# A change to a kernel

A Trainium2 kernel in raw Bass. Each change is traced through the code before it is run; then its result is given, and at the end why.

## The inputs

From the reference program:

~~~python
kernel_name = 'mk_gnn_ffn_d2_gnn_r8_1fa3ff'
~~~

The reference program's inputs, by name, type and shape:

~~~text
x: float32 [3750, 512]
src: int32 [60000]
dst: int32 [60000]
edge_type_8: int32 [60000]
edge_weight: float32 [60000]
L0_gnn_Wfc: float32 [8, 64, 512]
L0_gnn_Wa: float32 [8, 128]
L0_gnn_w1: float32 [256, 512]
L0_gnn_b1: float32 [256]
L0_gnn_w2: float32 [512, 256]
L0_gnn_b2: float32 [512]
L0_gnn_ln_g: float32 [512]
L0_gnn_ln_b: float32 [512]
L0_ffn_gate_weight: float32 [512, 16]
L0_ffn_w1: float32 [16, 512, 512]
L0_ffn_b1: float32 [16, 512]
L0_ffn_w2: float32 [16, 512, 512]
L0_ffn_b2: float32 [16, 512]
L1_gnn_W: float32 [512, 512]
L1_gnn_a_src: float32 [8, 64]
L1_gnn_a_dst: float32 [8, 64]
L1_gnn_et_emb: float32 [8, 8]
L1_gnn_ln_gamma: float32 [512]
L1_gnn_ln_beta: float32 [512]
L1_ffn_Wr: float32 [8, 512]
L1_ffn_br: float32 [8]
L1_ffn_W1: float32 [8, 512, 256]
L1_ffn_b1: float32 [8, 256]
L1_ffn_W2: float32 [8, 256, 512]
L1_ffn_b2: float32 [8, 512]
~~~

## The kernel

This version passes the check below. Parts that the changes do not touch are left out, as marked.

~~~python
from contextlib import ExitStack
import concourse.bass as bass
from concourse import mybir
F32 = mybir.dt.float32
BF16 = mybir.dt.bfloat16
I32 = mybir.dt.int32
ALU = mybir.AluOpType
ACT = mybir.ActivationFunctionType
AX = mybir.AxisListType.X
P = 128
N = 3750
D = 512
KC = D // P
NT = -(-N // P)
NPAD = NT * P
H, DH = 8, 64
E = 60000
CH = 16
GE = 256
J = GE // P
GC = 15
CL = GC * GE
EPAD = CH * CL
NG = EPAD // GE
NGR = -(-E // GE)
SB = 2 * GE
TBLK = 5
HD = D // 2
GS = GC - 2 * TBLK
SBT = 6
LEAD = 4
DR = 5
PICKS = CH * TBLK
# ... lines 34 to 38 left out
STEPS = NGR + NT - 1
OPEN = 4
SCALE_BLOCK = 16
SCALE_RING = 64
SLOTS = 8
LOOK = NT - SLOTS
RING = LOOK + 5
WIDE = RING + 7
WIDE_FROM = 128
WIDE_GROUP = 104
HD = D // 2
GP = NG // 2
WORD = 256
PAD_DST = NPAD - 1
EPS = 1e-5
BIG = 1.0e30
TB = 3
NB = NT // TB
BT = TB * P
DFF0 = 256
# ... lines 59 to 67 left out
assert NT % TB == 0 and MT % TB == 0 and NGR < WORD and GP <= P and J == 2 and PQ * Q0 == CAP and NG >= NGR and P * CH * GC * J == EPAD
class Chain:
    def __init__(self, eng, sem):
        self.eng, self.sem, self.base, self.k, self.i, self.per = eng, sem, 0, 0, None, 0
# ... lines 72 to 90 left out
def setup(k):
    nc = k.nc
    with ExitStack() as ctx:
        sem = lambda n: nc.alloc_semaphore(name="setup_" + n)
        sb = lambda n, s, d: ctx.enter_context(nc.sbuf_tensor("setup_" + n, s, d))
# ... lines 96 to 148 left out
def normalise(k, out, t):
    return k.nc.vector.tensor_scalar(out, k.x[:, t, :], k.mv[:, t, 0:1], k.rstd[:, bass.ds(t, 1)], ALU.subtract, ALU.mult)
def front(k, name, layer, I, w_dram, a_src_dram, a_dst_dram):
    nc = k.nc
    slope = 0.01 if layer == 0 else 0.2
    with ExitStack() as ctx:
        sem = lambda n: nc.alloc_semaphore(name=name + n)
# ... lines 156 to 162 stand in the diff
        NOH = NG * J // TO
        bf_view = lambda at, n: e[:, at:at + n // 2].bitcast(BF16)
        oh_lo = bf_view(0, 2 * TO * P).rearrange("p (u t n) -> p u t n", u=2, t=TO)
        oh_hi = bf_view(TO * P, 2 * TO * NT).rearrange("p (u t n) -> p u t n", u=2, t=TO)
# ... lines 167 to 169 left out
        upper = d[:, 3 * NG * J:4 * NG * J]
        lo_hi = upper.bitcast(BF16).rearrange("p (a n) -> p a n", a=2)
        hist, first, dump, empty = (d[:, 4 * NG * J + n * NT:4 * NG * J + (n + 1) * NT] for n in range(4))
        ck, cmp, freed, steps_f = (k.alpha[:, n * STEPS:(n + 1) * STEPS] for n in range(4))
# ... lines 174 to 188 stand in the diff
        table = sb("table", [P, 3, NT, H], BF16)
        s_src, s_dst_nodes = sb("s_src", [P, NT, H], F32), sb("s_dst", [P, NT, H], F32)
        room = d[:, KC * D:]
        rest = room[:, 0:NT * H].rearrange("p (t h) -> p t h", h=H)
        by_kind = room[:, NT * H:NT * H + P].rearrange("p (c h) -> p c h", h=H)
        et = room[:, NT * H + P:NT * H + P + H]
        spare = room[:, NT * H + P + H:]
# ... lines 196 to 202 stand in the diff
        carry_sum = sb("carry_sum", [H, CH + 2], F32)
        flags = wide[:, 0:CL].bitcast(BF16).rearrange("p (a n) -> p a n", a=2)
        group_of = w[:, 0:2, 0:STEPS]
        if layer == 0:
# ... lines 207 to 215 left out
        var_ready, std_ready, hn_ready, hn_turned, hn_t_ready = (
            sem("var_ready"), sem("std_ready"), sem("hn_ready"), sem("hn_turned"), sem("hn_t_ready"))
        wa_ready, scored, s_copied, s_stored, scattered, table_ready = (
            sem("wa_ready"), sem("scored"), sem("s_copied"), sem("s_stored"), sem("scattered"), sem("table_ready"))
        z_ready, z_copied, z_stored = sem("z_ready"), sem("z_copied"), [sem(f"z_stored{u}") for u in range(2)]
        gathered = [sem(f"gathered{n}") for n in range(GS * J)]
        turned, turn_copied = sem("turned"), sem("turn_copied")
        d_loaded = [sem(f"d_loaded{r}") for r in range(DR)]
        keys_loaded, tiles_loaded = ([sem(f"{n}_loaded{u}") for u in range(2)] for n in ("keys", "tiles"))
        onehot_ready, selected, mask_done, block_done = sem("onehot_ready"), sem("selected"), sem("mask_done"), sem("block_done")
# ... lines 226 to 230 left out
        rows_loaded, columns_ready, columns_made, wide_read, flags_ready, logs_in, logs_out = (
            sem(n) for n in ("rows_loaded", "columns_ready", "columns_made", "wide_read", "flags_ready", "logs_in", "logs_out"))
# ... lines 233 to 241 left out
        MP = -(-CL // 512)
        piece = lambda m: slice(m * 512, min(CL, (m + 1) * 512))
        turns_at = TURNS_AT[layer]
        turn_order = [turns_at[m] for m in sorted(turns_at)]
        with nc.Block() as block:
            @block.sync
            def _(sp):
# ... lines 249 to 263 left out
                if layer == 0:
                    sp.dma_start(dst_i, I["dst_groups"]).then_inc(dst_loaded, 16)
                    sp.dma_start(src_i, I["src_list"].rearrange("(p n) -> p n", p=P)).then_inc(dst_loaded, 16)
                    sp.dma_start(k.src_groups[:, :], I["src_groups"]).then_inc(lists_loaded, 16)
# ... lines 268 to 273 left out
                for c in range(CH):
                    rows = slice(c * H, (c + 1) * H)
                    if layer == 0:
                        sp.dma_start(wide[rows, :].bitcast(I32), I["dst_list"][c * CL:(c + 1) * CL + 2].partition_broadcast(H)).then_inc(wide_loaded, 16)
                    else:
                        sp.dma_start(wide[rows, 0:CL], I["weight_list"][c * CL:(c + 1) * CL].partition_broadcast(H)).then_inc(wide_loaded, 16)
                        sp.dma_start(e[rows, :].bitcast(I32), I["type_list"][c * CL:(c + 1) * CL].partition_broadcast(H)).then_inc(kinds_loaded, 16)
# ... lines 281 to 284 left out
                keys, tiles = (a.rearrange("(c f) -> c f", c=CH)[:, 0:S] for a in (k.src_key, k.src_tile))
# ... lines 286 to 294 left out
                for n in range(NT):
# ... lines 296 to 303 left out
                    sp.dma_start(k.z_rows.rearrange("(t p) d -> t p d", p=P)[n], z[:, n % 2, :]).then_inc(z_stored[n % 2], 16)
# ... lines 305 to 316 left out
            def _(pool):
                def pick(i):
                    for j in range(J):
                        for c in range(CH):
                            n = (i * J + j) * CH + c
                            at = (i * J + j) * P + c * H
                            pool.indirect_dma_start(picked[:, at:at + H], None, k.src_scores[:, :],
                                                    bass.IndirectOffsetOnAxis(k.src_chunks[:, n:n + 1], 0)).then_inc(gathered[i * J + j], 16)
# ... lines 325 to 337 left out
                for n in range(NT):
                    pool.indirect_dma_start(k.first_scores[:, :], bass.IndirectOffsetOnAxis(k.first_edge[:, n:n + 1], 0),
# ... lines 340 to 345 left out
            def _(dve):
# ... lines 347 to 356 left out
                def norm(b):
                    dve.wait_ge(std_ready, b + 1)
                    chain(v.reciprocal(k.rstd[:, b * SBT:(b + 1) * SBT], std[:, b * SBT:(b + 1) * SBT]))
                    for j in range(SBT):
# ... lines 361 to 363 left out
                        normalise(k, hn[:, n % 2, :], n).then_inc(hn_ready, 1)
# ... lines 365 to 393 left out
                def make_bounds(step):
                    if step == 0:
                        dve.wait_ge(wide_loaded, 16 * CH)
                        chain(v.tensor_tensor(bounds[:, PREV, :], dst[:, 0:CL], dst[:, 1:CL + 1], ALU.is_equal))
                    elif step == 1:
                        chain(v.tensor_tensor(bounds[:, NEXT, :], dst[:, 2:CL + 2], dst[:, 1:CL + 1], ALU.is_equal))
# ... lines 400 to 456 left out
                for u in range(2):
                    dve.wait_ge(z_stored[u], 16 * (NT // 2))
# ... lines 459 to 462 left out
                for m in range(PICKS + 1):
# ... lines 464 to 472 left out
                    if m < PICKS:
# ... lines 474 to 481 left out
                    if m >= 1:
# ... lines 483 to 485 left out
                        if m >= 3:
                            dve.wait_ge(block_done, m - 2)
# ... lines 488 to 490 left out
                if layer == 0:
# ... lines 492 to 495 left out
                    v.tensor_copy(k.group_freed[:, :], freed[0:1, 0:NGR])
# ... lines 497 to 503 left out
            def _(pe):
                def turn(n):
                    pe.wait_ge(hn_ready, n + 1)
                    if n >= 2:
                        pe.wait_ge(hn_t_ready, n - 1)
                    for c in range(KC):
                        mm = nc.tensor.transpose(k.ps[n % 2][:, c * P:(c + 1) * P], hn[:, n % 2, c * P:(c + 1) * P], k.ident[:, :])
                    mm.then_inc(hn_turned, 1)
                def score(g):
                    tiles = group_tiles(g)
                    pe.wait_ge(hn_t_ready, tiles[-1] + 1)
                    if g >= 2:
                        pe.wait_ge(s_taken, g - 1)
                    for c in range(KC):
                        mm = nc.tensor.matmul(k.ps[2 + g % 2][0:2 * H, 0:len(tiles) * P], wa[:, c, :], hn_t(c, slice(tiles[0] * P, (tiles[-1] + 1) * P)),
# ... lines 519 to 550 left out
                for n in range(NT):
                    if n >= 2:
                        pe.wait_ge(z_copied, n - 1)
                    for c in range(KC):
                        mm = nc.tensor.matmul(k.ps[3 + n % 2][:, :], hn_t(c, slice(n * P, (n + 1) * P)), w[:, c, :], start=(c == 0), stop=(c == KC - 1))
# ... lines 556 to 572 left out
                def turn_block(m):
                    kind, n = turn_order[m]
                    if kind == "g":
                        for j in range(J):
                            pe.wait_ge(gathered[n * J + j], 16 * CH)
                    else:
                        pe.wait_ge(d_loaded[n % DR], (n // DR + 1) * 32)
                    if m >= 1:
                        pe.wait_ge(turn_copied, m)
                    for j in range(J):
                        block_in = picked[:, picked_at(n, j)] if kind == "g" else g_d[:, n % DR, j, :]
                        mm = nc.tensor.transpose(k.ps[0][:, j * P:(j + 1) * P], block_in, k.ident[:, :])
                    mm.then_inc(turned, 1)
                for m in range(PICKS + 1):
                    if m < PICKS:
# ... lines 588 to 597 left out
                    if m >= 1:
# ... lines 599 to 601 left out
                        nc.tensor.matmul(sums[b], k.spread[0:HT * H, at:at + P], masked[0:HT * H, (m - 1) % 2, :],
                                         start=(c == 0), stop=(c == CH - 1)).then_inc(block_done, 1)
                if layer == 0:
# ... lines 605 to 610 left out
                    mm.then_inc(columns_made, 1)
            @block.scalar
            def _(act):
# ... lines 614 to 617 left out
                def load_dst(n):
                    for j in range(J):
                        act.dma_start(g_d[:, n % DR, j, :].rearrange("p (c h) -> p c h", c=CH), first[n, j]).then_inc(d_loaded[n % DR], 16)
                def take_scores(g):
# ... lines 622 to 627 left out
                    nc.scalar.copy(s_t[:, g % 2, 0:w_], k.ps[2 + g % 2][0:2 * H, 0:w_]).then_inc(s_taken, 1)
                root(0)
                root(1)
                for n in range(NT):
                    at = slice(n * P, (n + 1) * P)
                    if n % SBT == 0 and n // SBT + 1 < NT // SBT and n > 0:
# ... lines 634 to 641 stand in the diff
                    take_scores(g)
                for n in range(NT):
                    act.wait_ge(z_ready, n + 1)
                    if n >= 2:
                        act.wait_ge(z_stored[n % 2], 16 * (n // 2))
                    elif layer == 0:
                        act.wait_ge(table_filled, 16)
                    nc.scalar.copy(z[:, n % 2, :], k.ps[3 + n % 2][:, :]).then_inc(z_copied, 1)
# ... lines 650 to 654 left out
                for m, (kind, n) in enumerate(turn_order):
                    if (kind, n) == ("d", 0):
                        act.wait_ge(scattered, 16 * NT)
                        for r in range(DR):
# ... lines 659 to 661 left out
                    nc.scalar.copy(out, k.ps[0][:, 0:GE]).then_inc(turn_copied, 1)
                    if kind == "d" and n + DR < GC:
                        load_dst(n + DR)
                for b in range(TBLK):
                    act.wait_ge(block_done, (CH - 1) * TBLK + b + 1)
                    nc.scalar.copy(e[:, b * SB:(b + 1) * SB], sums[b])
        PIECES = 5
        PW = CL // PIECES
        PT = PW // P
        av = k.alpha[:, :].rearrange("p (c g j h) -> p c g j h", c=CH, g=GC, j=J)
# ... lines 672 to 678 left out
        def take_back(copy, u):
            own = turns_of(u)
            return copy(ag[:, own.start:own.stop, :, :], k.ps[2 + u % TR][:, 0:len(own) * P].rearrange("p (n c h) -> p n c h", c=CH, h=H))
        with nc.Block() as block:
# ... lines 683 to 688 stand in the diff
                chain = Chain(dve, scan_chain)
                turns = [0]
                def scan(out, vals, backwards):
                    step = -1 if backwards else 1
                    near, far = (NEXT, TO_LAST) if backwards else (PREV, TO_FIRST)
                    chain(v.tensor_tensor_scan(out[:, ::step], bounds[:, near, ::step], vals[:, ::step], -BIG, ALU.add, ALU.max))
                    end = out[:, 0:1] if backwards else out[:, CL - 1:CL]
# ... lines 696 to 706 left out
                def scan_sum(out, vals):
                    chain(v.tensor_tensor_scan(out[:, :], flags[:, 0, :], vals[:, :], 0.0, ALU.mult, ALU.add))
                    v.tensor_scalar(cc[:, 2, 0, :], k.chunk_sel[:, 1:CH + 1], out[:, CL - 1:CL], None, ALU.mult).then_inc(to_pe, 1)
# ... lines 710 to 722 left out
                v.tensor_copy(pen[:, 0:1], bounds[:, TO_FIRST, CL - 1:CL])
# ... lines 724 to 728 left out
                if layer == 0:
                    dve.wait_ge(columns_made, 1)
# ... lines 731 to 737 left out
                if layer == 1:
                    chain(v.tensor_tensor(e[:, :], e[:, :], wide[:, 0:CL], ALU.mult))
# ... lines 740 to 751 left out
                chain(v.tensor_copy(pen[:, 2:3], flags[:, 1, CL - 1:CL]))
# ... lines 753 to 769 left out
            def _(act):
# ... lines 771 to 791 left out
                for u in range(1, TGS, 2):
                    act.wait_ge(back_pe, turns_of(u)[-1] + 1)
                    take_back(nc.scalar.copy, u).then_inc(back_act, 1)
            @block.tensor
            def _(pe):
                for n in range(5):
                    pe.wait_ge(to_pe, 2 * n + 1)
                    nc.tensor.matmul(k.ps[0][0:H, 0:2 * CH], k.head_sel[:, :], cc[:, values_of[n], :, :].rearrange("p a c -> p (a c)"),
                                     start=True, stop=True).then_inc(from_pe, 1)
                    pe.wait_ge(to_pe, 2 * n + 2)
                    shifted = carry[:, 2:CH + 2] if backwards_of[n] else (carry_sum if values_of[n] == 2 else carry)[:, 0:CH]
                    nc.tensor.matmul(k.ps[1][:, 0:CH], k.head_sel_t[:, :], shifted, start=True, stop=True).then_inc(from_pe, 1)
                for n in range(TURNS):
                    u = n // TG
                    if n % PT == 0:
                        pe.wait_ge(from_act, PIECES + n // PT + 1)
# ... lines 808 to 819 stand in the diff
        cleared, shift_ready, act_chain, std_ready, inverse_ready = (sem(n) for n in ("cleared", "shift_ready", "act_chain", "std_ready", "inverse_ready"))
# ... lines 821 to 830 stand in the diff
            return n - RING if n < WIDE_FROM else -1 if n < WIDE_FROM + WIDE - RING else n - WIDE
        def onehot_at(n):
            at = onehot_slot(n)
            return onehot[:, at, :, :] if at < RING else k.alpha[:, (at - RING) * J * P:(at - RING + 1) * J * P].rearrange("p (j n) -> p j n", j=J)
        def look(g):
# ... lines 836 to 838 left out
        with nc.Block() as block:
            @block.scalar
            def _(act):
                chain = Chain(act, act_chain)
                bank = lambda t: k.banks[:, (t + 1) % OPEN, :]
                def begin(t):
                    if layer == 0:
                        nc.scalar.copy(bank(t), k.zero_bf[:, 0:1].to_broadcast([P, D])).then_inc(zeroed, 1)
# ... lines 847 to 866 left out
                    if layer == 1:
                        moments(t)
                    if t + OPEN < NT:
                        begin(t + OPEN)
                if layer == 1:
# ... lines 872 to 885 stand in the diff
                    sp.wait_ge(summed, sp.value_load(k.group_freed[0:1, n:n + 1], min_val=1, max_val=STEPS))
                    sp.sem_inc(slot_free, 1)
            @block.vector
            def _(dve):
                v = nc.vector
                def load_scales(b):
                    g, wide = b * SCALE_BLOCK, min(SCALE_BLOCK, NGR - b * SCALE_BLOCK) * J * H
                    at = g % SCALE_RING * J * H
                    return v.tensor_copy(scales[:, at:at + wide], k.alpha[:, g * J * H:g * J * H + wide]).then_inc(scales_ready, 1)
# ... lines 895 to 905 left out
                for g in range(NGR):
# ... lines 907 to 912 left out
                    if g % SCALE_BLOCK == SCALE_BLOCK // 2 and g + SCALE_BLOCK // 2 < NGR:
                        load_scales(g // SCALE_BLOCK + 1)
                    for j in range(J):
                        dve.wait_ge(gathered[slot(g)][j], (g // SLOTS + 1) * 16)
                    z = zg[:, slot(g), :, :].rearrange("p j (h d) -> p (j h) d", h=H)
# ... lines 918 to 927 left out
            def _(pe):
# ... lines 929 to 932 left out
                def word(n):
                    x = pe.value_load(k.step_word[0:1, n:n + 1], min_val=WORD + 1, max_val=NT * WORD + NGR)
                    return nc.snap(x & (WORD - 1), [mybir.EngineType.PE], min_val=1, max_val=NGR), nc.snap(x >> 8, [mybir.EngineType.PE], min_val=1, max_val=NT)
                def places(group, tile):
                    return nc.snap(group & (SLOTS - 1), [mybir.EngineType.PE]), nc.snap(tile & (OPEN - 1), [mybir.EngineType.PE])
                group, tile = word(0)
                at, bank = places(group, tile)
                for n in range(STEPS):
# ... lines 941 to 943 left out
                    for j in range(J):
                        mm = nc.tensor.matmul(k.banks[:, bass.ds(bank, 1), :].rearrange("p a n -> p (a n)"), onehot_at(n)[:, j, :],
                                              zg[:, bass.ds(at, 1), j, :].rearrange("p a n -> p (a n)"), start=False, stop=True, skip_group_check=True)
# ... lines 947 to 950 left out
                    at, bank = places(group, tile)
# ... lines 952 to 991 left out
def finish_layer0(k, I):
    nc = k.nc
    name = "fin0_"
    with ExitStack() as ctx:
# ... lines 996 to 1008 stand in the diff
        y_t = room[:, 0:KC * BT].rearrange("p (c n) -> p c n", c=KC)
        x_t = room[:, KC * BT:2 * KC * BT].rearrange("p (c n) -> p c n", c=KC)
        h_t = room[:, 2 * KC * BT:2 * KC * BT + F * BT].rearrange("p (f n) -> p f n", f=F)
        stat = sb("stat", [P, TB, 6], F32)
# ... lines 1013 to 1022 left out
        with nc.Block() as block:
            @block.sync
            def _(sp):
                sp.dma_start(w1[:, :, :], I["L0_gnn_w1T"].rearrange("(c p) n -> p c n", p=P)).then_inc(loaded, 16)
                sp.dma_start(w2[:, :, :], I["L0_gnn_w2T"].rearrange("(c p) n -> p c n", p=P)).then_inc(loaded, 16)
                sp.dma_start(b1[:, :], I["L0_gnn_b1T"]).then_inc(loaded, 16)
                sp.dma_start(gw[:, :, :], I["L0_ffn_gate_weight"].rearrange("(c p) n -> p c n", p=P)).then_inc(loaded, 16)
                for n, a in enumerate(("L0_gnn_b2", "L0_gnn_ln_g", "L0_gnn_ln_b")):
                    sp.dma_start(rowp[:, n, :], I[a].partition_broadcast(P)).then_inc(loaded, 16)
                tiles = lambda rows, n: rows.rearrange("(i j p) d -> i p j d", j=TB, p=P)[n]
                for n in range(NB):
                    sp.wait_ge(x_ready, n + 1)
                    sp.dma_start(tiles(k.x_rows, n), k.x[:, n * TB:(n + 1) * TB, :]).then_inc(x_stored, 16)
                    sp.wait_ge(xn_ready, n + 1)
                    sp.dma_start(tiles(k.hn_rows, n), xn[:, :, :]).then_inc(xn_stored, 16)
                sp.wait_ge(x_stored, 16 * NB)
                sp.wait_ge(xn_stored, 16 * NB)
            @block.vector
            def _(dve):
                v = nc.vector
                chain = Chain(dve, chain_sem)
                def join(n):
                    a = node_sums(k, n * TB, TB)
                    dve.wait_ge(ex_ready, n + 1)
                    chain(v.scalar_tensor_tensor(a, a, 0.0, halves(ex[:, :, :]), ALU.max, ALU.add))
                    dve.wait_ge(hn_ready, n + 1)
                    v.tensor_tensor(a, a, halves(hn[:, n % 2]), ALU.add).then_inc(y_ready, 1)
# ... lines 1050 to 1076 left out
            def _(act):
                chain = Chain(act, act_chain)
                def norm(n):
                    for j in range(TB):
                        t = n * TB + j
                        ins = nc.scalar.activation(hn[:, n % 2, j, :], k.x[:, t, :], ACT.Identity, bias=shift1[:, t:t + 1], scale=k.rstd[:, t:t + 1])
                    ins.then_inc(hn_ready, 1)
                def expo(n):
                    chain(nc.scalar.activation(halves(ex[:, :, :]), node_sums(k, n * TB, TB), ACT.Relu, scale=-1.0))
                    nc.scalar.activation(ex[:, :, :], ex[:, :, :], ACT.Exp, scale=-1.0).then_inc(ex_ready, 1)
                def take(turned, n, out, at):
                    for j in range(TB):
                        act.wait_ge(turned, n * TB + (j + 1))
                        nc.scalar.copy(out[:, :, j * P:(j + 1) * P], k.ps[(at + j) % 2][:, :].rearrange("p (c n) -> p c n", c=KC)).then_inc(turn_copied, 1)
                def hidden(n):
                    if n > 0:
                        act.wait_ge(o_ready, n * TB)
                    for f in range(F):
                        act.wait_ge(h_ready, n * F + (f + 1))
# ... lines 1096 to 1136 left out
            def _(pe):
# ... lines 1138 to 1149 left out
                def hidden(n, at):
                    pe.wait_ge(turn_copied, at)
                    for f in range(F):
                        if n > 0:
                            pe.wait_ge(h_done, (n - 1) * F + f + 1)
                        for c in range(KC):
                            mm = nc.tensor.matmul(k.ps[2 + f][:, 0:BT], w1[:, c, f * P:(f + 1) * P], y_t[:, c, :], start=(c == 0), stop=(c == KC - 1))
                        mm.then_inc(h_ready, 1)
                def second(n):
                    pe.wait_ge(h_done, n * F + F)
                    for j in range(TB):
                        if n > 0:
                            pe.wait_ge(o_read, (n - 1) * TB + j + 1)
                        for f in range(F):
                            mm = nc.tensor.matmul(k.ps[4 + j][:, :], h_t[:, f, j * P:(j + 1) * P], w2[:, f, :], start=(f == 0), stop=(f == F - 1))
# ... lines 1165 to 1191 left out
def finish_layer1(k, I):
    nc = k.nc
    name = "fin1_"
    with ExitStack() as ctx:
        sem = lambda n: nc.alloc_semaphore(name=name + n)
        sb = lambda n, s, d: ctx.enter_context(nc.sbuf_tensor(name + n, s, d))
        rowp = sb("rowp", [P, 2, D], F32)
        gw = sb("gw", [P, KC, E1], F32)
        hn = sb("hn", [P, 2, TB, D], F32)
        xn = sb("xn", [P, TB, D], F32)
        x_t = k.alpha[:, 0:KC * BT].rearrange("p (c n) -> p c n", c=KC)
# ... lines 1203 to 1210 left out
        with nc.Block() as block:
            @block.sync
            def _(sp):
                for n, a in enumerate(("L1_gnn_ln_gamma", "L1_gnn_ln_beta")):
                    sp.dma_start(rowp[:, n, :], I[a].partition_broadcast(P)).then_inc(loaded, 16)
                sp.dma_start(gw[:, :, :], I["L1_ffn_WrT"].rearrange("(c p) n -> p c n", p=P)).then_inc(loaded, 16)
                blocks = lambda rows: rows.rearrange("(i j p) d -> i p j d", j=TB, p=P)
                for n in range(NB):
                    sp.wait_ge(xn_ready, n + 1)
                    sp.dma_start(blocks(k.routed_rows[:, 0:D])[n], xn[:, :, :]).then_inc(xn_stored, 16)
                    sp.dma_start(blocks(k.out[0:NPAD])[n], k.x[:, n * TB:(n + 1) * TB, :]).then_inc(x_stored, 16)
                sp.wait_ge(xn_stored, 16 * NB)
                sp.wait_ge(x_stored, 16 * NB)
            @block.vector
            def _(dve):
                v = nc.vector
                chain = Chain(dve, chain_sem)
                row = lambda n: rowp[:, n, :].unsqueeze(1).to_broadcast([P, TB, D])
                for n in range(NB):
                    res, xb = hn[:, n % 2], k.x[:, n * TB:(n + 1) * TB, :]
                    dve.wait_ge(hn_ready, n + 1)
                    if n == 0:
                        dve.wait_ge(loaded, 48)
                    chain(v.tensor_tensor(res, res, row(0), ALU.mult))
                    chain(v.tensor_tensor(xb, xb, res, ALU.add))
                    if n >= 1:
                        renew(k, dve, chain, n - 1, std2[:, :], std2_ready, shift, x_ready)
                    chain(v.tensor_tensor(xb, xb, row(1), ALU.add))
                    tile_moments(k, chain, k.mv[:, n * TB:(n + 1) * TB, :], stat, xb).then_inc(moments_ready, 1)
                renew(k, dve, chain, NB - 1, std2[:, :], std2_ready, shift, x_ready)
            @block.scalar
            def _(act):
# ... lines 1243 to 1247 left out
                def take(n):
                    if n > 0:
                        act.wait_ge(scored, n)
                    for j in range(TB):
                        act.wait_ge(x_turned, n * TB + (j + 1))
                        nc.scalar.copy(x_t[:, :, j * P:(j + 1) * P], k.ps[j][:, :].rearrange("p (c n) -> p c n", c=KC)).then_inc(turn_copied, 1)
# ... lines 1254 to 1271 left out
            def _(pe):
                pe.wait_ge(loaded, 48)
                for n in range(NB):
                    pe.wait_ge(xn_ready, n + 1)
                    for j in range(TB):
                        if n > 0:
                            pe.wait_ge(turn_copied, (n - 1) * TB + j + 1)
                        for c in range(KC):
                            mm = nc.tensor.transpose(k.ps[j][:, c * P:(c + 1) * P], xn[:, j, c * P:(c + 1) * P], k.ident[:, :])
                        mm.then_inc(x_turned, 1)
                    pe.wait_ge(turn_copied, n * TB + TB)
                    for j in range(TB):
                        t = n * TB + j
                        for c in range(KC):
                            mm = nc.tensor.matmul(k.ps[7][:, t * E1:(t + 1) * E1], x_t[:, c, j * P:(j + 1) * P], gw[:, c, :], start=(c == 0), stop=(c == KC - 1))
                    mm.then_inc(scored, 1)
def choose_tokens(k, I):
    nc = k.nc
    name = "choose_"
    with ExitStack() as ctx:
        sem = lambda n: nc.alloc_semaphore(name=name + n)
        sb = lambda n, s, d: ctx.enter_context(nc.sbuf_tensor(name + n, s, d))
# ... lines 1294 to 1329 left out
        with nc.Block() as block:
            @block.sync
            def _(sp):
                w1, w2, b1, b2 = k.chosen_weights
                sp.dma_start(b1[:, :, :], I["L0_ffn_b1T"]).then_inc(k.b_loaded, 16)
                for u in range(2):
                    sp.dma_start(w1[:, u, :, :], I["L0_ffn_w1"].rearrange("e (c p) n -> e p c n", p=P)[u]).then_inc(k.w_loaded[u], 16)
                    sp.dma_start(w2[:, u, :, :], I["L0_ffn_w2"].rearrange("e (c p) n -> e p c n", p=P)[u]).then_inc(k.w_loaded[u], 16)
                    sp.dma_start(b2[:, u, :], I["L0_ffn_b2"][u].partition_broadcast(P)).then_inc(k.w_loaded[u], 16)
# ... lines 1339 to 1430 left out
            def _(act):
                act.wait_ge(to_act, 1)
                nc.scalar.activation(logits[:, :, :], logits[:, :, :], ACT.Exp).then_inc(from_act, 1)
                act.wait_ge(aff_turned, 1)
                nc.scalar.copy(aff_cols[:, :], k.ps[5][:, 0:GROUPS * P]).then_inc(cols_ready, 1)
            @block.tensor
            def _(pe):
                pe.wait_ge(aff_ready, 1)
                for n in range(GROUPS):
                    mm = nc.tensor.transpose(k.ps[5][:, n * P:(n + 1) * P], aff_te[:, n * EG:(n + 1) * EG, :].rearrange("p t e -> p (t e)"), k.ident[:, :])
                mm.then_inc(aff_turned, 1)
                with pe.Fori(0, 15) as b:
                    pe.wait_ge(counted, b + 1)
                    nc.tensor.matmul(k.ps[0][:, 0:3], same[:, :], count[:, :], start=True, stop=True).then_inc(totals_ready, 1)
                pe.wait_ge(counted, 16)
                nc.tensor.matmul(k.ps[6][:, 0:2 * E0], k.ones[:, :], halves_of[:, :, :].rearrange("p n e -> p (n e)"), start=True, stop=True).then_inc(totals_ready, 1)
                pe.wait_ge(to_pe, 1)
                for s in range(2):
                    flat = sel[:, s].rearrange("p e t -> p (e t)")
                    nc.tensor.matmul(k.ps[1 + s][:, 0:E0 * NT], k.before[:, :], flat, start=True, stop=True)
                    mm = nc.tensor.matmul(k.ps[3 + s][:, 0:E0 * NT], k.ones[:, :], flat, start=True, stop=True)
                mm.then_inc(from_pe, 1)
def experts0(k, I):
    nc = k.nc
    name = "exp0_"
    F = I["L0_ffn_w1"].shape[2] // P
    U, AHEAD0 = 2, 3
    with ExitStack() as ctx:
        sem = lambda n: nc.alloc_semaphore(name=name + n)
        sb = lambda n, s, d: ctx.enter_context(nc.sbuf_tensor(name + n, s, d))
        w1, w2, b1, b2 = k.chosen_weights
# ... lines 1462 to 1473 left out
        gathered = [sem(f"gathered{u}") for u in range(U)]
# ... lines 1475 to 1484 left out
        with nc.Block() as block:
            @block.sync
            def _(sp):
                with sp.Fori(0, ER - 1) as i:
                    for u in range(U):
                        sp.wait_ge(y_ready, i * (U * Q0) + (u * Q0 + Q0))
                        e = i * U + (u + U)
                        sp.dma_start(w1[:, u, :, :], I["L0_ffn_w1"].rearrange("e (c p) n -> e p c n", p=P)[e]).then_inc(w_loaded[u], 16)
                        sp.dma_start(w2[:, u, :, :], I["L0_ffn_w2"].rearrange("e (c p) n -> e p c n", p=P)[e]).then_inc(w_loaded[u], 16)
                        sp.wait_ge(y_done, i * (U * Q0) + (u * Q0 + Q0 + U * Q0))
                        sp.dma_start(b2[:, u, :], I["L0_ffn_b2"][e].partition_broadcast(P)).then_inc(w_loaded[u], 16)
            @block.gpsimd
            def _(pool):
                def gather(n, u):
                    wait_here(pool, gather_tok_ready, n + 1, passed)
                    for q in range(Q0):
                        pool.indirect_dma_start(xg[:, u, q, :], None, k.hn_rows[:, :],
                                                bass.IndirectOffsetOnAxis(gather_tok[:, u, q:q + 1], 0)).then_inc(gathered[u], 16)
# ... lines 1503 to 1519 left out
            def _(dve):
# ... lines 1521 to 1533 left out
                def body(i, lists, last):
                    for u in range(U):
# ... lines 1536 to 1540 left out
                        v.tensor_copy(add_tok[:, u, :], tokens[:, bass.ds(e * Q0, Q0)]).then_inc(add_tok_ready, 1)
                        dve.wait_ge(w_loaded[u], i * 48 + 48)
                        for q in range(Q0):
                            dve.wait_ge(y_ready, i * (U * Q0) + (u * Q0 + q + 1))
                            if q == 0 and not last:
                                v.tensor_copy(gather_tok[:, u, :], tokens[:, bass.ds(e * Q0 + U * Q0, Q0)]).then_inc(gather_tok_ready, 1)
# ... lines 1547 to 1568 left out
            def _(act):
# ... lines 1570 to 1574 left out
                def take_list(n, bank, b):
                    act.wait_ge(list_summed, n + 1)
                    nc.scalar.copy(listed[:, b, :, :].rearrange("p q f -> p (q f)"), k.ps[bank][0:PQ, 0:Q0 * 5]).then_inc(list_copied, 1)
                def body(i, lists, last):
                    for u in range(U):
                        for f in range(F):
                            act.wait_ge(h_ready, i * (U * F) + (u * F + f + 1))
# ... lines 1582 to 1595 left out
            def _(pe):
                def turn(n, u, i, h_count):
                    pe.wait_ge(gathered[u], i * (16 * Q0) + 16 * Q0)
# ... lines 1599 to 1613 left out
                def body(i, lists, last):
                    for u in range(U):
# ... lines 1616 to 1625 left out
                        pe.wait_ge(h_done, i * (U * F) + (u * F + F))
# ... lines 1627 to 1641 left out
def chosen_experts(k, I):
    nc = k.nc
    F = I["L0_ffn_w1"].shape[2] // P
    with ExitStack() as ctx:
        sb = lambda n, s, d: ctx.enter_context(nc.sbuf_tensor("exp0_" + n, s, d))
        k.chosen_weights = sb("w1", [P, 2, KC, D], F32), sb("w2", [P, 2, F, D], F32), sb("b1", [P, E0, F], F32), sb("b2", [P, 2, D], F32)
        k.place = sb("place", [P, E0, NT], BF16)
        k.by_quarter = sb("by_quarter", [P, E0, NT, Q0, 5], BF16)
        k.b_loaded, k.w_loaded = nc.alloc_semaphore(name="exp0_b_loaded"), [nc.alloc_semaphore(name=f"exp0_w_loaded{u}") for u in range(2)]
        choose_tokens(k, I)
        experts0(k, I)
def route1(k, I):
    nc = k.nc
    name = "route1_"
    with ExitStack() as ctx:
        sem = lambda n: nc.alloc_semaphore(name=name + n)
        sb = lambda n, s, d: ctx.enter_context(nc.sbuf_tensor(name + n, s, d))
# ... lines 1659 to 1696 left out
        with nc.Block() as block:
            @block.sync
            def _(sp):
                sp.dma_start(br[:, :], I["L1_ffn_br"].partition_broadcast(P)).then_inc(br_loaded, 16)
                w1, w2, b1, b2 = k.expert_weights
                sp.dma_start(w1[:, :, :, :], I["L1_ffn_W1"].rearrange("e (c p) n -> p e c n", p=P)).then_inc(k.weights_loaded, 16)
                sp.dma_start(b1[:, :, :].rearrange("p e n -> p (e n)"), I["L1_ffn_b1"].rearrange("e n -> (e n)").partition_broadcast(P)).then_inc(k.weights_loaded, 16)
                sp.dma_start(w2[:, :, :, :], I["L1_ffn_W2"].rearrange("e (c p) n -> p e c n", p=P)).then_inc(k.weights_loaded, 16)
                sp.dma_start(b2[:, :, :].rearrange("p e n -> p (e n)"), I["L1_ffn_b2"].rearrange("e n -> (e n)").partition_broadcast(P)).then_inc(k.weights_loaded, 16)
            @block.gpsimd
            def _(pool):
                g = nc.gpsimd
                g.iota(tile_at[:, :], pattern=[[P, MT]], base=0, channel_multiplier=0, allow_small_or_imprecise_dtypes=True)
                g.iota(spare_row[:, :], pattern=[[P, MT]], base=N, channel_multiplier=1, allow_small_or_imprecise_dtypes=True)
                g.iota(dump[:, :], pattern=[[P, 2]], base=MT * P, channel_multiplier=1, allow_small_or_imprecise_dtypes=True).then_inc(consts, 1)
# ... lines 1712 to 1804 left out
            def _(act):
                act.wait_ge(to_act, 1)
                nc.scalar.activation(lg[:, :, :], lg[:, :, :], ACT.Exp).then_inc(from_act, 1)
                act.wait_ge(combine_ready, 1)
                act.dma_start(k.routed_rows[:, D:].rearrange("(t p) e -> p t e", p=P), combine[:, :, :]).then_inc(combine_stored, 16)
                act.wait_ge(combine_stored, 16)
            @block.tensor
            def _(pe):
                pe.wait_ge(to_pe, 1)
                flat = both[:, :, :].rearrange("p e t -> p (e t)")
                nc.tensor.matmul(k.ps[0][:, 0:E1 * NT], k.before[:, :], flat, start=True, stop=True)
                nc.tensor.matmul(k.ps[1][:, 0:E1 * NT], k.ones[:, :], flat, start=True, stop=True).then_inc(from_pe, 1)
                pe.wait_ge(named_ready, 1)
                for n in range(W2):
                    if n % WB == 0:
                        pe.wait_ge(low_ready, n // WB + 1)
                    mm = nc.tensor.matmul(k.ps[2][:, 0:2 * MT], low[:, n // WB % LOWS, n % WB, :], named[:, n, :, :].rearrange("p a m -> p (a m)"), start=(n == 0), stop=(n == W2 - 1))
                    if n % WB == WB - 1:
                        mm.then_inc(low_taken, 1)
def experts1(k, I):
    nc = k.nc
    name = "exp1_"
    with ExitStack() as ctx:
        sem = lambda n: nc.alloc_semaphore(name=name + n)
        sb = lambda n, s, d: ctx.enter_context(nc.sbuf_tensor(name + n, s, d))
        w1, w2, b1, b2 = k.expert_weights
# ... lines 1831 to 1843 left out
        with nc.Block() as block:
            @block.sync
            def _(sp):
                sp.sem_inc(landed, TB)
                with sp.Fori(0, R) as i:
                    for j in range(TB):
                        sp.wait_ge(added[j], i * 16 + 16)
                        sp.sem_inc(landed, 1)
            @block.gpsimd
            def _(pool):
                def gather(n):
                    pool.indirect_dma_start(xin[:, n % TB, :], None, k.routed_rows[:, :],
                                            bass.IndirectOffsetOnAxis(k.slot_tokens[:, n:n + 1], 0)).then_inc(x_loaded[n % TB], 16)
                def scatter(n):
                    wait_here(pool, landed, pool.value_load(k.scatter_after[0:1, n:n + 1], min_val=TB, max_val=MT + TB), passed)
                    pool.wait_ge(y_scaled, TB + n + 1)
                    pool.indirect_dma_start(k.out[:, :], bass.IndirectOffsetOnAxis(k.slot_rows[:, n:n + 1], 0),
                                            y[:, n % TB, :], None, compute_op=ALU.add).then_inc(added[n % TB], 16)
                for n in range(TB):
                    gather(n)
                for i in range(R):
                    for n in range(i * TB + 2 * TB if i else TB, min(MT, i * TB + 3 * TB)):
                        pool.wait_ge(x_t_ready, n + 1)
                        gather(n)
                    for j in range(TB):
                        scatter(i * TB + j)
            @block.vector
            def _(dve):
# ... lines 1872 to 1878 left out
                def body(i, last):
                    expert = [dve.value_load(k.tile_expert[0:1, bass.ds(i * TB + j, 1)], min_val=0, max_val=E1 - 1) for j in range(TB)]
                    for j in range(TB):
                        dve.wait_ge(g_ready, i * TB + (j + 1 + TB))
                        v.tensor_tensor(h[:, j, :], k.ps[3 + j][:, 0:DFF1], b1[:, bass.ds(expert[j], 1), :].rearrange("p a n -> p (a n)"),
# ... lines 1884 to 1888 left out
                    for j in range(TB):
                        ins = v.tensor_copy(gate[:, j:j + 1], gates[:, j, bass.ds(expert[j], 1)])
# ... lines 1891 to 1894 left out
                    for j in range(TB):
                        dve.wait_ge(y_ready, i * TB + (j + 1))
                        dve.wait_ge(landed, i * TB + (j + 1))
                        v.tensor_tensor(y[:, j, :], k.ps[3 + j][:, :], b2[:, bass.ds(expert[j], 1), :].rearrange("p a n -> p (a n)"),
# ... lines 1899 to 1905 left out
            def _(act):
                act.sem_inc(y_scaled, TB)
                with act.Fori(0, R) as i:
                    for j in range(TB):
                        act.wait_ge(h_ready, i * TB + (j + 1))
                        nc.scalar.activation(h[:, j, :], h[:, j, :], ACT.Gelu_apprx_tanh).then_inc(gelu_done, 1)
                    act.wait_ge(gate_ready, i + 1)
                    for j in range(TB):
                        act.wait_ge(y_done, i * TB + (j + 1 + TB))
                        nc.scalar.activation(y[:, j, :], y[:, j, :], ACT.Copy, scale=gate[:, j:j + 1]).then_inc(y_scaled, 1)
            @block.tensor
            def _(pe):
# ... lines 1918 to 1924 left out
                def body(i, last):
                    expert = [pe.value_load(k.tile_expert[0:1, bass.ds(i * TB + j, 1)], min_val=0, max_val=E1 - 1) for j in range(TB)]
                    for j in range(TB):
                        pe.wait_ge(x_t_ready, i * TB + (j + 1 + TB))
                        pe.wait_ge(y_done, i * TB + (j + 1))
                        for c in range(KC):
                            mm = nc.tensor.matmul(k.ps[3 + j][:, 0:DFF1], x_t[:, j, c, :], w1[:, bass.ds(expert[j], 1), c, :].rearrange("p a n -> p (a n)"),
# ... lines 1932 to 1940 left out
                    for j in range(TB):
                        pe.wait_ge(h_t_ready, i * TB + (j + 1))
                        for f in range(F1):
                            mm = nc.tensor.matmul(k.ps[3 + j][:, :], h_t[:, j, f, :], w2[:, bass.ds(expert[j], 1), f, :].rearrange("p a n -> p (a n)"),
# ... lines 1945 to 1955 left out
def routed_experts(k, I):
    nc = k.nc
    with ExitStack() as ctx:
        sb = lambda n, s: ctx.enter_context(nc.sbuf_tensor("exp1_" + n, s, F32))
        k.expert_weights = sb("w1", [P, E1, KC, DFF1]), sb("w2", [P, E1, F1, D]), sb("b1", [P, E1, DFF1]), sb("b2", [P, E1, D])
        k.weights_loaded = nc.alloc_semaphore(name="weights_loaded")
        k.slot_rows = ctx.enter_context(nc.sbuf_tensor("exp1_slot_rows", [P, MT], I32))
        k.scatter_after = ctx.enter_context(nc.sbuf_tensor("exp1_scatter_after", [1, MT], I32))
        route1(k, I)
        experts1(k, I)
def build(nc, I, out):
    k = Core()
    k.nc = nc
    with ExitStack() as ctx:
        sb = lambda n, s, d: ctx.enter_context(nc.sbuf_tensor(n, s, d))
        k.banks = ctx.enter_context(nc.psum_tensor("bank", [P, 8, 512], F32))
# ... lines 1972 to 1975 left out
        k.run_bounds = dram("run_bounds", (4, P, CL), BF16)
        k.z_rows = dram("z_rows", (NPAD, D))
# ... lines 1978 to 1986 left out
        k.before = sb("before", [P, P], F32)
# ... lines 1988 to 2006 left out
        k.group_freed = sb("group_freed", [1, NGR], I32)
# ... lines 2008 to 2010 left out
        k.src_groups = sb("src_groups", [P, NG * J], I32)
# ... lines 2012 to 2021 left out
            with nc.cleanup_on_exit():
                run(k, *args)
        stage(setup)
        for layer in range(2):
# ... lines 2026 to 2031 stand in the diff
                    k.res_rstd = k.token_slots[:, 0:NT, 0].bitcast(F32)
                k.acc_all = gnn.enter_context(nc.sbuf_tensor(f"acc{layer}", [P, NT, D], F32))
                stage(aggregate, f"aggregate{layer}_", layer)
                stage(finish_layer0 if layer == 0 else finish_layer1, I)
# ... lines 2036 to 2039 left out
def kernel(**inputs):
# ... lines 2041 to 2049 left out
    arrays = {
        "x": a["x"],
        "src_groups": by_group(src), "src_chunks": by_chunk(src), "dst_groups": by_group(dst),
# ... lines 2053 to 2070 left out
    I = {n: nc.dram_tensor("in_" + n, v.shape, mb.dt.from_np(v.dtype), kind="ExternalInput").ap() for n, v in arrays.items()}
# ... lines 2072 to 2075 left out
~~~

## The check

Each version is built for the chip and then run in the instruction-level simulator with its race detector on. The run must end, and the outputs must be finite and agree with the reference within bounds. A version can fail by a data race, a semaphore race, a deadlock, NaN or inf, wrong values, a read of memory that it has not written, or a refusal by the build. The simulator fills memory that was never written with NaN and refuses most reads of bytes that still belong to an earlier tile.

## Change 1, to the kernel above

~~~diff
--- before.py
+++ after.py
@@ -156,7 +156,7 @@
         sb = lambda n, s, d: ctx.enter_context(nc.sbuf_tensor(name + n, s, d))
         e = sb("e", [P, CL], F32)
         d = sb("d", [P, CL], F32)
-        edge = sb("edge", [P, 3, CL], F32)
+        edge = sb("edge", [P, 2, CL], F32)
         spread_out = k.alpha
         wide = sb("wide", [P, CL + 2], F32)
         TO = 16
@@ -174,15 +174,23 @@
         base_row = k.alpha[:, 4 * STEPS:5 * STEPS]
         kt, kg, g256 = k.alpha[:, 6 * STEPS:6 * STEPS + NT], k.alpha[:, 6 * STEPS + NT:6 * STEPS + 2 * NT], k.alpha[:, 7 * STEPS:8 * STEPS]
         S = TBLK * SB
-        early = sb("early", [P, 2 * S], BF16)
-        w = sb("w", [P, KC, D], F32)
-        z = sb("z", [P, 2, D], F32)
+        lent = k.zg[:, :, :, :].rearrange("p r j d -> p (r j d)")
+        early = lent[:, 0:S].bitcast(BF16)
+        w = lent[:, 2 * S:2 * S + KC * D].rearrange("p (c d) -> p c d", c=KC)
+        z = lent[:, 2 * S + KC * D:2 * S + KC * D + 2 * D].rearrange("p (a d) -> p a d", a=2)
+        late = lent[:, S:2 * S]
+        last_dst = sb("last_dst", [P, CL - S], F32)
         hn, a_b = (early[:, n * 2 * 2 * D:(n + 1) * 2 * 2 * D].bitcast(F32).rearrange("p (a d) -> p a d", a=2) for n in range(2))
-        late_rows = edge[:, 2, 0:S].bitcast(BF16)
+        late_rows = late.bitcast(BF16)
         row_slots = [a.rearrange("p (r n) -> p r n", r=2) for a in (early[:, :], late_rows)]
         onehot = w[:, :, :].rearrange("p c n -> p (c n)").bitcast(BF16).rearrange("p (u a n) -> p u a n", u=OH, a=2)
         masked = z
-        hn_t = lambda c, at: (k.alpha[:, at] if c == KC - 1 else edge[:, c, at])
+        def hn_t(c, at):
+            if c < 2:
+                return edge[:, c, at]
+            if c == KC - 1:
+                return k.alpha[:, at]
+            return late[:, at] if at.stop <= S else last_dst[:, at.start - S:at.stop - S]
         bounds = edge[:, 0:2, :].rearrange("p a n -> p (a n)").bitcast(BF16).rearrange("p (a n) -> p a n", a=4)
         PREV, NEXT, TO_FIRST, TO_LAST = range(4)
         bn = sb("bn", [P, 2, SBT, 6], F32)
@@ -196,7 +204,7 @@
         wa = spare[:, 0:KC * 2 * H].rearrange("p (c n) -> p c n", c=KC)
         incl, std = (spare[:, KC * 2 * H + n * NT:KC * 2 * H + (n + 1) * NT] for n in range(2))
         picked = d[:, TBLK * SB:]
-        g_d = edge[:, 2, S:].rearrange("p (r j n) -> p r j n", r=DR, j=J)
+        g_d = last_dst[:, :].rearrange("p (r j n) -> p r j n", r=DR, j=J)
         cc = sb("cc", [P, 3, 2, CH], F32)
         pen = sb("pen", [P, 3], F32)
         carry = sb("carry", [H, CH + 2], F32)
@@ -634,8 +642,9 @@
                         root(n // SBT + 1)
                     act.wait_ge(hn_turned, n + 1)
                     turned_x = k.ps[n % 2].rearrange("p (c n) -> p c n", c=KC)
-                    nc.scalar.copy(edge[:, :, at], turned_x[:, 0:KC - 1, :])
-                    nc.scalar.copy(k.alpha[:, at], turned_x[:, KC - 1, :]).then_inc(hn_t_ready, 1)
+                    nc.scalar.copy(edge[:, :, at], turned_x[:, 0:2, :])
+                    nc.scalar.copy(hn_t(2, at), turned_x[:, 2, :])
+                    nc.scalar.copy(hn_t(3, at), turned_x[:, 3, :]).then_inc(hn_t_ready, 1)
                     if n >= LEAD and (n - LEAD) % SG == SG - 1:
                         take_scores((n - LEAD) // SG)
                 for g in range((NT - LEAD) // SG, NSG):
@@ -683,6 +692,15 @@
             @block.sync
             def _(sp):
                 sp.wait_ge(bounds_stored if layer == 0 else bounds_loaded, 16)
+            @block.gpsimd
+            def _(pool):
+                for u in range(2):
+                    pool.wait_ge(z_stored[u], 16 * (NT // 2))
+                if layer == 0:
+                    pool.wait_ge(columns_made, 1)
+                pool.wait_ge(block_done, PICKS)
+                for g in range(SLOTS):
+                    gather_group(k, pool, g)
             @block.vector
             def _(dve):
                 v = nc.vector
@@ -808,12 +826,19 @@
                     if n % TG == 0 and u >= TR:
                         pe.wait_ge((back_out, back_act)[u % 2], (u - TR) // 2 + 1)
                     nc.tensor.transpose(k.ps[2 + u % TR][:, n % TG * P:(n % TG + 1) * P], e[:, n * P:(n + 1) * P], k.ident[:, :]).then_inc(back_pe, 1)
+def slot(g):
+    return (g + 1) % SLOTS
+def gather_group(k, pool, g):
+    for j in range(J):
+        n = g * J + j
+        pool.indirect_dma_start(k.zg[:, slot(g), j, :], None, k.z_rows[:, :],
+                                bass.IndirectOffsetOnAxis(k.src_groups[:, n:n + 1], 0)).then_inc(k.gathered[slot(g)][j], 16)
 def aggregate(k, name, layer):
     nc = k.nc
     with ExitStack() as ctx:
         sem = lambda n: nc.alloc_semaphore(name=name + n)
         sb = lambda n, s, d: ctx.enter_context(nc.sbuf_tensor(name + n, s, d))
-        zg = sb("zg", [P, SLOTS, J, D], F32)
+        zg, gathered = k.zg, k.gathered
         onehot = sb("onehot", [P, RING, J, P], F32)
         lanes_copied, scales_ready, onehot_ready, msg_ready, summed, zeroed, evicted, slot_free = (
             sem(n) for n in ("lanes_copied", "scales_ready", "onehot_ready", "msg_ready", "summed", "zeroed", "evicted", "slot_free"))
@@ -821,10 +846,8 @@
         if layer == 1:
             shift, total = (k.weights[:, :, n] for n in range(2))
             squares = k.token_slots[:, 0:NT, 1].bitcast(F32)
-        gathered = [[sem(f"gathered{r}_{j}") for j in range(J)] for r in range(SLOTS)]
         lanes = k.banks[:, OPEN + 1, 0:P]
         scales = k.banks[:, 6:8, :].rearrange("p b n -> p (b n)")
-        slot = lambda g: (g + 1) % SLOTS
         def onehot_slot(n):
             return n % RING if n < WIDE_FROM else RING + n - WIDE_FROM if n < WIDE_FROM + WIDE - RING else onehot_slot(n - WIDE)
         def onehot_before(n):
@@ -872,14 +895,9 @@
                     nc.scalar.activation(squares, squares, ACT.Sqrt, bias=k.eps[:, 0:1], scale=1.0 / D).then_inc(std_ready, 1)
             @block.gpsimd
             def _(pool):
-                for g in range(NGR):
-                    r = slot(g)
-                    if g >= SLOTS:
-                        pool.wait_ge(slot_free, g - SLOTS + 1)
-                    for j in range(J):
-                        n = g * J + j
-                        pool.indirect_dma_start(zg[:, r, j, :], None, k.z_rows[:, :],
-                                                bass.IndirectOffsetOnAxis(k.src_groups[:, n:n + 1], 0)).then_inc(gathered[r][j], 16)
+                for g in range(SLOTS, NGR):
+                    pool.wait_ge(slot_free, g - SLOTS + 1)
+                    gather_group(k, pool, g)
             @block.sync
             def _(sp):
                 for n in range(NGR - SLOTS):
@@ -996,13 +1014,16 @@
         sem = lambda n: nc.alloc_semaphore(name=name + n)
         sb = lambda n, s, d: ctx.enter_context(nc.sbuf_tensor(name + n, s, d))
         F = DFF0 // P
-        w1 = sb("w1", [P, KC, DFF0], F32)
-        w2 = sb("w2", [P, F, D], F32)
+        lent = k.zg[:, :, :, :].rearrange("p r j d -> p (r j d)")
+        places = [0, KC * DFF0, KC * DFF0 + F * D, KC * DFF0 + F * D + 2 * TB * D, KC * DFF0 + F * D + 3 * TB * D]
+        w1, w2, hn, ex = (lent[:, places[n]:places[n + 1]] for n in range(4))
+        w1 = w1.rearrange("p (c n) -> p c n", c=KC)
+        w2 = w2.rearrange("p (f n) -> p f n", f=F)
+        hn = hn.rearrange("p (u t n) -> p u t n", u=2, t=TB)
+        ex = ex.rearrange("p (t n) -> p t n", t=TB)
         b1 = sb("b1", [P, F], F32)
         rowp = sb("rowp", [P, 3, D], F32)
         gw = sb("gw", [P, KC, E0], F32)
-        hn = sb("hn", [P, 2, TB, D], F32)
-        ex = sb("ex", [P, TB, D], F32)
         res = sb("res", [P, TB, D], F32)
         xn = sb("xn", [P, TB, D], F32)
         room = k.alpha[:, :]
@@ -2026,6 +2047,8 @@
             w, a_src, a_dst = (("L0_gnn_WfcT", "L0_gnn_a_src", "L0_gnn_a_dst"), ("L1_gnn_WT", "L1_gnn_a_src", "L1_gnn_a_dst"))[layer]
             with ExitStack() as gnn:
                 k.alpha = gnn.enter_context(nc.sbuf_tensor(f"alpha{layer}", [P, NG * J * H], F32))
+                k.zg = gnn.enter_context(nc.sbuf_tensor(f"zg{layer}", [P, SLOTS, J, D], F32))
+                k.gathered = [[nc.alloc_semaphore(name=f"gathered{layer}_{r}_{j}") for j in range(J)] for r in range(SLOTS)]
                 stage(front, f"front{layer}_", layer, I, I[w], I[a_src], I[a_dst])
                 if layer == 1:
                     k.res_shift = gnn.enter_context(nc.sbuf_tensor("res_shift", [P, NT], F32))
~~~

### Trace

1. Diff in order.
 - `edge` shrinks from 3 to 2 rows of `CL`.
 - `early`, `late`, `w`, `z` become slices of `k.zg`; `last_dst` is new; `hn_t` becomes a function; `g_d` moves to `last_dst`.
 - ACT copies the turned tile with three copies instead of two.
 - The second block of `front` gets a gpsimd body that waits `z_stored`, `columns_made` (layer 0) and `block_done`, then issues groups 0..7.
 - `slot` and `gather_group` become module functions.
 - `aggregate` uses `k.zg` and `k.gathered`; its Pool loop starts at `SLOTS`.
 - `finish_layer0` places `w1`, `w2`, `hn`, `ex` in `k.zg`.
 - The layer scope allocates `k.zg` and 16 semaphores per layer.

2. Ranges in `lent`. `k.zg` is 8·2·512 = 8192 floats per partition. With S = 5·512 = 2560: `early` is 0..2560 (5120 bf16, as before), `late` 2560..5120, `w` 5120..7168, `z` 7168..8192. They are disjoint and fill the tensor exactly. `hn` and `a_b` use bf16 0..4096 of 5120. `last_dst` has 3840 − 2560 = 1280 floats, and `g_d` needs DR·J·P = 5·2·128 = 1280.

3. `hn_t`. Tile 0 gives `late[:, 0:128]`; tile 19 stops at 2560 and stays in `late`; tile 20 starts at 2560 and gives `last_dst[:, 0:128]`; tile 29 gives 1152:1280. Could a score group cross 2560 and form a negative start? `SG` and `group_tiles` are left out. One matmul output fits 512 columns, so at most 4 tiles. With four tiles the groups end at 16, 20, 24, so none crosses. A group of three would cross at 18..20. `LEAD = 4` points to four; the printed lines do not settle it, and they show no crossing.

4. The copies. `edge[:, :, at]` is now [P,2,128] against `turned_x[:, 0:2, :]`; planes 2 and 3 follow. The increment sits on the third copy, and the Trainium skill's PSUM page calls ScalarE's queue strict FIFO, so `hn_t_ready` at n+1 covers all three. Sources stay in PSUM and destinations in SBUF as fp32: legal.

5. Hazards inside block one. Old `late_rows` lay on plane 2, columns 0..S, and old `g_d` on plane 2 from S. New `late_rows` lies on `late` and new `g_d` on `last_dst`, which are the same two halves of plane 2. `onehot` still overlays `w`, `masked` still overlays `z`. Every overlap is the old overlap, so the old waits (`z_stored` before masks, `scattered` before `load_dst`) guard the same pairs.

6. Early gathers against lent bytes. Eight groups fill all eight slots, (g+1)%8 = 1..7,0, hence the whole of `lent`. Who still reads there?
 - `z` as source of stores: `wait_ge(z_stored[u], 16*15)` for both u covers all 30 tiles, and also orders the DRAM writes of `z_rows` before the gathers read them. Each `z_stored[u]` takes 15 stores, so 240 is the full count.
 - `hn_t` and `w` as matmul operands precede `z_ready`, then `z_copied`, then the stores.
 - `masked` and `onehot`: PE raises `block_done` for m−1 = 0..79, so PICKS = 80 means the last mask matmul is done. Its mask came after selection and the one-hots, so the reads of `row_slots` that make one-hots precede it.
 - `group_of` in `w`: the layer 0 matmul raises `columns_made`, waited for by Pool.

7. Could DVE in block two read `group_of` after `columns_made`, beside Pool's gather? Lines 731 to 737 are left out. The printed names show the columns product going through PE, whose result is in PSUM; no printed block-two line names `w`, `early`, `late` or `z`. The scans use `e`, `d`, `wide`, `bounds`, `flags`, `cc`, `pen`, and `bounds` lies in `edge[:, 0:2]`. The visible part yields no conflict.

8. Index list. `gather_group` reads `k.src_groups` columns 0..15. In layer 0 it is loaded with `lists_loaded` by SP in block one. The waits on `lists_loaded` are left out. The score gathers that read `k.src_chunks` have to finish before `turned`, masks and the rest, and these lists look to be loaded on that semaphore. Layer 1 reads a long-landed list.

9. Semaphores. `k.gathered` is allocated outside the stage, so the front's stage cleanup, which surrounds `run`, has no allocation of it in its scope. DVE in `aggregate` still waits `(g // SLOTS + 1) * 16`: g = 0 wants 16 on slot 1, supplied by front; g = 8 wants 32, supplied by aggregate's first trip after `slot_free >= 1`; g = 234 is slot 3, wanting 480. The previous gather of a semaphore has been consumed before `slot_free` lets the next go, so no two in-flight DMAs share one. The removed waits are none: the old code skipped the wait for g < 8. SP's NGR−SLOTS increments match Pool's 227 waits. Each layer allocates its own 16, so layer 1 starts from its own zeros. 32 extra names stay small against the 256 on the core, of which some are reserved.

10. Engine neighbours. No other gpsimd body stands in that block. Pool waits only for things produced in block one, so no cycle with block two. Indirect gathers run on Pool, as required, and write SBUF. As its destination a gather touches only `k.zg`, which stays allocated, and the first use in aggregate waits on it.

11. `finish_layer0`. `places` = 0, 1024, 2048, 5120, 6656, inside 8192. `w1` is 4·256, `w2` 2·512, `hn` 2·3·512, `ex` 3·512: all match. Their loads begin in the stage after aggregate, just as the reused space did before. All indexing (`hn[:, n % 2]`, `ex[:, :, :]`) suits an access pattern too.

12. Space. Front: removed 15360 (plane 2) + 10240 + 8192 + 4096 = 37888 bytes; added 32768 + 5120 = 37888. Exactly equal. Aggregate has the same sum, with `onehot` of 27·1024 = 27648 bytes on top. `finish_layer0` grows by 32768 − 26624 = 6144 but holds 18 KiB of large tiles where aggregate holds 27 KiB. `finish_layer1` gains 32 KiB; its `rowp`, `hn`, `xn` are 22 KiB, again below aggregate's peak on the same base.

13. Weighing. No printed line gives a fault. The riskiest access is the gather of groups 0..7 over `w`, `z`, `early` and `late` while block two runs; `pool.wait_ge(block_done, PICKS)`, with the `z_stored` and `columns_made` waits, closes it. What remains is in left-out lines: group width against the 2560 split, the `lists_loaded` wait, and stage cleanup with outside semaphores. The forecast is a pass.

Verdict before the run: it passes the check (chance of passing: 77 in 100).

### Result

The version passed the check.

## Why change 1 passed

A near version read memory that it had not written, or went out of bounds:

~~~text
RuntimeError: Attempt to read data for sbuf tensor aggregate0_zg (id: 68) accessed memory that's potentially conflicting with
  - front0_zg (line 157, 
~~~

From that version to this one:

~~~diff
--- before.py
+++ after.py
@@ -47,5 +47,4 @@
 WIDE_FROM = 128
 WIDE_GROUP = 104
-BELOW = (4, 4)
 HD = D // 2
 GP = NG // 2
@@ -176,7 +175,4 @@
         kt, kg, g256 = k.alpha[:, 6 * STEPS:6 * STEPS + NT], k.alpha[:, 6 * STEPS + NT:6 * STEPS + 2 * NT], k.alpha[:, 7 * STEPS:8 * STEPS]
         S = TBLK * SB
-        below = sb("below", [P, BELOW[layer]], F32)
-        k.zg = sb("zg", [P, SLOTS, J, D], F32)
-        print("AT front", k.zg, dir(k.zg))
         lent = k.zg[:, :, :, :].rearrange("p r j d -> p (r j d)")
         early = lent[:, 0:S].bitcast(BF16)
@@ -843,8 +839,6 @@
         sem = lambda n: nc.alloc_semaphore(name=name + n)
         sb = lambda n, s, d: ctx.enter_context(nc.sbuf_tensor(name + n, s, d))
-        gathered = k.gathered
+        zg, gathered = k.zg, k.gathered
         onehot = sb("onehot", [P, RING, J, P], F32)
-        k.zg = zg = sb("zg", [P, SLOTS, J, D], F32)
-        print("AT agg", k.zg)
         lanes_copied, scales_ready, onehot_ready, msg_ready, summed, zeroed, evicted, slot_free = (
             sem(n) for n in ("lanes_copied", "scales_ready", "onehot_ready", "msg_ready", "summed", "zeroed", "evicted", "slot_free"))
@@ -1021,11 +1015,14 @@
         sb = lambda n, s, d: ctx.enter_context(nc.sbuf_tensor(name + n, s, d))
         F = DFF0 // P
-        w1 = sb("w1", [P, KC, DFF0], F32)
-        w2 = sb("w2", [P, F, D], F32)
+        lent = k.zg[:, :, :, :].rearrange("p r j d -> p (r j d)")
+        places = [0, KC * DFF0, KC * DFF0 + F * D, KC * DFF0 + F * D + 2 * TB * D, KC * DFF0 + F * D + 3 * TB * D]
+        w1, w2, hn, ex = (lent[:, places[n]:places[n + 1]] for n in range(4))
+        w1 = w1.rearrange("p (c n) -> p c n", c=KC)
+        w2 = w2.rearrange("p (f n) -> p f n", f=F)
+        hn = hn.rearrange("p (u t n) -> p u t n", u=2, t=TB)
+        ex = ex.rearrange("p (t n) -> p t n", t=TB)
         b1 = sb("b1", [P, F], F32)
         rowp = sb("rowp", [P, 3, D], F32)
         gw = sb("gw", [P, KC, E0], F32)
-        hn = sb("hn", [P, 2, TB, D], F32)
-        ex = sb("ex", [P, TB, D], F32)
         res = sb("res", [P, TB, D], F32)
         xn = sb("xn", [P, TB, D], F32)
@@ -2051,4 +2048,5 @@
             with ExitStack() as gnn:
                 k.alpha = gnn.enter_context(nc.sbuf_tensor(f"alpha{layer}", [P, NG * J * H], F32))
+                k.zg = gnn.enter_context(nc.sbuf_tensor(f"zg{layer}", [P, SLOTS, J, D], F32))
                 k.gathered = [[nc.alloc_semaphore(name=f"gathered{layer}_{r}_{j}") for j in range(J)] for r in range(SLOTS)]
                 stage(front, f"front{layer}_", layer, I, I[w], I[a_src], I[a_dst])
~~~

The change starts the gathers of groups 0 to 7 in `front` and reads them in `aggregate`, across a stage boundary. It could break most easily if the written tensor and the read tensor were not one allocation. `k.zg = gnn.enter_context(nc.sbuf_tensor(f"zg{layer}", ...))` in the layer scope makes them one, and `zg, gathered = k.zg, k.gathered` reads it back.

The near version made `k.zg = sb("zg", ...)` inside `front` and again `k.zg = zg = sb("zg", ...)` inside `aggregate`. The gathers wrote `front0_zg`; the later read named `aggregate0_zg`. The message names exactly that pair, so bytes at the shared place still counted as the first tensor's. The deciding rule is the check's own, shown in the message: most reads under a new tensor of bytes that still belong to an earlier one are refused. Whether the chip would return the right data there was not run.

Two further risks are closed by code. The lent parts are protected by `z_stored[u]` at 16·15 = 240 each, `block_done` at 80 and, in layer 0, `columns_made`. On the reading side, `dve.wait_ge(gathered[slot(g)][j], (g // SLOTS + 1) * 16)` holds the first use, on semaphores that also live in the layer scope.

The trace in hindsight. The forecast was right. Step 10 decided it, with "touches only `k.zg`, which stays allocated"; step 6 closed the reuse of the lent bytes.

Step 9 is false in "32 extra names": the old `aggregate` already made 8·2 = 16 `gathered` semaphores per layer, 32 over two, so no name is added and only the lifetime grows.

Steps 3 (group width), 6 and 7 (readers of `group_of`), 8 (`lists_loaded`) and 9 (stage cleanup) rested on left-out lines or a guess. The pass settles these doubts for the simulator, together with the space sums.

To carry over. When a transfer is started in one stage and waited for and read in the next, check that the destination tensor and its semaphores are allocated once, in a scope enclosing both stages; most reads through a second tensor in the same place, of bytes that still belong to the first, are refused by this check.
